# Token halves of the xproj result stacked on partitions 0–63 and 64–127, with the dt projection done in pairs of channel blocks on 64-row PE tiles

A Trainium2 kernel in raw Bass, reviewed for correctness before it was run.

## The reference

~~~python
import numpy as np
import jax
import jax.numpy as jnp
def _softmax(x, axis=-1):
    return jax.nn.softmax(x, axis=axis)
def _gelu(x):
    return jax.nn.gelu(x, approximate=True)
def _silu(x):
    return jax.nn.silu(x)
def _sigmoid(x):
    return jax.nn.sigmoid(x)
def _layernorm(x, axis=-1, eps=1e-05):
    m = jnp.mean(x, axis=axis, keepdims=True)
    v = jnp.var(x, axis=axis, keepdims=True)
    return (x - m) / jnp.sqrt(v + eps)
def _scatter_add(tgt, idx, src, axis=0):
    return tgt.at[idx].add(src)
def _segment_sum(src, seg, n):
    return jax.ops.segment_sum(src, seg, n)
kernel_name = 'mk_seq_postln_d1_jaxref_r4_10acc4'
def setup_inputs(seed: int=0):
    np.random.seed(seed)
    _w = jnp.asarray
    def _L0_attn_setup():
        import jax, jax.numpy as jnp
        import numpy as np
        D_MODEL = 256
        D_STATE = 16
        D_CONV = 4
        EXPAND = 2
        D_INNER = EXPAND * D_MODEL
        DT_RANK = D_MODEL // 16
        BATCH = 4
        SEQ = 512
        key = jax.random.key(seed)
        ks = jax.random.split(key, 9)
        s = lambda k, shape, sc: jax.random.normal(k, shape, jnp.float32) * sc
        x = s(ks[0], (BATCH, SEQ, D_MODEL), 1.0)
        W_in = s(ks[1], (2 * D_INNER, D_MODEL), D_MODEL ** (-0.5))
        conv_w = s(ks[2], (D_INNER, D_CONV), D_CONV ** (-0.5))
        conv_b = s(ks[3], (D_INNER,), 0.02)
        W_xproj = s(ks[4], (DT_RANK + 2 * D_STATE, D_INNER), D_INNER ** (-0.5))
        W_dt = s(ks[5], (D_INNER, DT_RANK), DT_RANK ** (-0.5))
        b_dt = jax.random.uniform(ks[6], (D_INNER,), jnp.float32, -4.0, -1.0)
        A_log = jnp.log(jnp.tile(jnp.arange(1, D_STATE + 1, dtype=jnp.float32), (D_INNER, 1)))
        D_skip = jnp.ones((D_INNER,), jnp.float32)
        W_out = s(ks[7], (D_MODEL, D_INNER), D_INNER ** (-0.5))
        return dict(x=x, W_in=W_in, conv_w=conv_w, conv_b=conv_b, W_xproj=W_xproj, W_dt=W_dt, b_dt=b_dt, A_log=A_log, D_skip=D_skip, W_out=W_out)
    _L0_attn_in = _L0_attn_setup()
    def _L0_ffn_setup():
        import jax, jax.numpy as jnp
        import numpy as np
        DIM = 256
        HIDDEN = 768
        SCALE = 1.0 / 127.0
        def _dequant(w_int, dtype):
            return w_int.astype(dtype) * jnp.asarray(SCALE, dtype)
        key = jax.random.key(seed)
        k_x, k_g, k_u, k_d = jax.random.split(key, 4)
        x = jax.random.normal(k_x, (4, 512, DIM), dtype=jnp.float32)
        w_gate = jax.random.randint(k_g, (HIDDEN, DIM), -127, 128, dtype=jnp.int32)
        w_up = jax.random.randint(k_u, (HIDDEN, DIM), -127, 128, dtype=jnp.int32)
        w_down = jax.random.randint(k_d, (DIM, HIDDEN), -127, 128, dtype=jnp.int32)
        return {'x': x, 'w_gate': w_gate, 'w_up': w_up, 'w_down': w_down}
    _L0_ffn_in = _L0_ffn_setup()
    _d = {'L0_attn_x': _L0_attn_in['x'], 'L0_attn_W_in': _L0_attn_in['W_in'], 'L0_attn_conv_w': _L0_attn_in['conv_w'], 'L0_attn_conv_b': _L0_attn_in['conv_b'], 'L0_attn_W_xproj': _L0_attn_in['W_xproj'], 'L0_attn_W_dt': _L0_attn_in['W_dt'], 'L0_attn_b_dt': _L0_attn_in['b_dt'], 'L0_attn_A_log': _L0_attn_in['A_log'], 'L0_attn_D_skip': _L0_attn_in['D_skip'], 'L0_attn_W_out': _L0_attn_in['W_out'], 'L0_ffn_w_gate': _L0_ffn_in['w_gate'], 'L0_ffn_w_up': _L0_ffn_in['w_up'], 'L0_ffn_w_down': _L0_ffn_in['w_down']}
    _x0 = _d['L0_attn_x']
    _d['L0_attn_x'] = jax.random.normal(jax.random.fold_in(jax.random.key(seed), 1), (8, 1024, 256), dtype=_x0.dtype)
    del _x0
    return _d
def reference(L0_attn_x, L0_attn_W_in, L0_attn_conv_w, L0_attn_conv_b, L0_attn_W_xproj, L0_attn_W_dt, L0_attn_b_dt, L0_attn_A_log, L0_attn_D_skip, L0_attn_W_out, L0_ffn_w_gate, L0_ffn_w_up, L0_ffn_w_down):
    def _L0_attn_ref(x, W_in, conv_w, conv_b, W_xproj, W_dt, b_dt, A_log, D_skip, W_out):
        import jax, jax.numpy as jnp
        import numpy as np
        D_MODEL = 256
        D_STATE = 16
        D_CONV = 4
        EXPAND = 2
        D_INNER = EXPAND * D_MODEL
        DT_RANK = D_MODEL // 16
        BATCH = 4
        SEQ = 512
        silu = jax.nn.silu
        xz = jnp.einsum('bld,ed->ble', x, W_in)
        xi, z = jnp.split(xz, 2, axis=-1)
        K = conv_w.shape[1]
        L = xi.shape[1]
        xpad = jnp.pad(xi, ((0, 0), (K - 1, 0), (0, 0)))
        xc = sum((xpad[:, k:k + L, :] * conv_w[:, k] for k in range(K)))
        u = silu(xc + conv_b)
        dbl = jnp.einsum('blc,ec->ble', u, W_xproj)
        dt = jax.nn.softplus(jnp.einsum('blr,cr->blc', dbl[..., :DT_RANK], W_dt) + b_dt)
        Bs = dbl[..., DT_RANK:DT_RANK + D_STATE]
        Cs = dbl[..., DT_RANK + D_STATE:]
        A = -jnp.exp(A_log)
        def step(h, inp):
            dt_t, B_t, C_t, u_t = inp
            dA = jnp.exp(dt_t[:, :, None] * A)
            h = h * dA + (dt_t * u_t)[:, :, None] * B_t[:, None, :]
            y = jnp.einsum('bcs,bs->bc', h, C_t)
            return (h, y)
        h0 = jnp.zeros((x.shape[0], D_INNER, D_STATE), x.dtype)
        xs = (jnp.swapaxes(dt, 0, 1), jnp.swapaxes(Bs, 0, 1), jnp.swapaxes(Cs, 0, 1), jnp.swapaxes(u, 0, 1))
        _, ys = jax.lax.scan(step, h0, xs)
        y = jnp.swapaxes(ys, 0, 1) + u * D_skip
        y = y * silu(z)
        return jnp.einsum('blc,dc->bld', y, W_out)
    def _L0_ffn_ref(x, w_gate, w_up, w_down):
        import jax, jax.numpy as jnp
        import numpy as np
        DIM = 256
        HIDDEN = 768
        SCALE = 1.0 / 127.0
        def _dequant(w_int, dtype):
            return w_int.astype(dtype) * jnp.asarray(SCALE, dtype)
        wg = _dequant(w_gate, x.dtype)
        wu = _dequant(w_up, x.dtype)
        wd = _dequant(w_down, x.dtype)
        gate = jnp.einsum('bsd,hd->bsh', x, wg)
        up = jnp.einsum('bsd,hd->bsh', x, wu)
        h = jax.nn.silu(gate) * up
        return jnp.einsum('bsh,dh->bsd', h, wd)
    x = L0_attn_x
    x = _layernorm(x + _L0_attn_ref(x, L0_attn_W_in, L0_attn_conv_w, L0_attn_conv_b, L0_attn_W_xproj, L0_attn_W_dt, L0_attn_b_dt, L0_attn_A_log, L0_attn_D_skip, L0_attn_W_out), axis=-1)
    x = _layernorm(x + _L0_ffn_ref(x, L0_ffn_w_gate, L0_ffn_w_up, L0_ffn_w_down), axis=-1)
    return x
_drawn_inputs = setup_inputs
def setup_inputs(seed=0):
    import zlib
    import numpy as np
    out = dict(_drawn_inputs(seed))
    spreads = {'L0_attn_D_skip': (1.0, 0.2)}
    factors = {'L0_attn_conv_b': 4.852}
    for name, (base, spread) in spreads.items():
        noise = np.random.default_rng([zlib.crc32(name.encode()), seed]).standard_normal(out[name].shape)
        drawn = base * np.exp(spread * noise) if base else spread * noise
        out[name] = jnp.asarray(drawn.astype(out[name].dtype))
    for name, factor in factors.items():
        out[name] = (out[name] * factor).astype(out[name].dtype)
    return out
~~~

## The kernel before

This version passed the check below.

Parts that the change does not touch are left out, as marked.

~~~python
from contextlib import ExitStack
import concourse.bass as bass
from concourse import mybir
P = 128
T = 512
TB = T // P
TS = 32
HTS = 8
DECAYS = 3
HS = 3
DM = 256
DI = 512
CB = DI // P
N = 16
R = 16
KW = 4
HD = 768
HB = HD // P
DH = DM // P
EPS = 1e-5
QUADS = CB * N // 4
LAPS = -(-QUADS // HS)
STEPS = CB * N
EXP_LN_SET = "natural_log_exp_and_others"
ALU = mybir.AluOpType
ACT = mybir.ActivationFunctionType
F32 = mybir.dt.float32
I32 = mybir.dt.int32
PE_SIDE = {
    (0, 1): [("sum", 14)], (0, 2): [("xi", 0)], (0, 3): [("xi", 1)], (1, 1): [("xi", 2)], (1, 2): [("sum", 15)],
    (1, 3): [("z", 0)], (2, 1): [("xi", 3), ("turn", 3)], (2, 3): [("sum", 0), ("z", 1), ("out", 0)],
    (3, 1): [("sum", 1)], (3, 3): [("z", 2)], (4, 1): [("z", 3)], (4, 2): [("out", 1)], (4, 3): [("sum", 2)],
    (5, 1): [("xproj", 0), ("sum", 3)], (5, 3): [("turn", 0)], (6, 1): [("sum", 4)],
    (6, 2): [("x1T", 0), ("x1T", 1)], (6, 3): [("dt", 0)], (7, 1): [("sum", 5)], (7, 2): [("dt", 1)],
    (7, 3): [("gate", 0)], (8, 1): [("sum", 6), ("dt", 2), ("dt", 3)], (8, 2): [("gate", 1)],
    (8, 3): [("gate", 2), ("up", 0)], (9, 0): [("up", 1)], (9, 1): [("sum", 7)], (9, 3): [("up", 2)],
    (10, 1): [("gate", 3), ("turn", 1), ("sum", 8)], (10, 3): [("gate", 4)], (11, 1): [("up", 3)],
    (11, 3): [("up", 4)], (12, 1): [("sum", 9), ("sum", 10)], (12, 3): [("gate", 5)], (13, 1): [("up", 5)],
    (13, 3): [("sum", 11)], (14, 1): [("turn", 2)], (14, 2): [("down", 0)], (15, 0): [("sum", 12)],
    (15, 1): [("down", 1)], (15, 3): [("sum", 13)],
}
ACT_SIDE = {
    (0, 0): [("hT", 60), ("log", 1)], (0, 1): [("hT", 61)], (0, 2): [("xi", 0), ("hT", 62), ("hT", 63)],
    (0, 3): [("xi", 1), ("hT", 0), ("hT", 1)], (1, 0): [("xi", 2)], (1, 2): [("hT", 2), ("hT", 3)],
    (2, 0): [("z", 0), ("y", 3), ("hT", 4), ("hT", 5)], (2, 1): [("xi", 3)], (2, 3): [("norm", 1)],
    (3, 1): [("hT", 6)], (3, 2): [("hT", 7), ("z", 1)], (4, 0): [("hT", 8), ("hT", 9)],
    (4, 1): [("hT", 10), ("hT", 11)],
    (4, 3): [("z", 2), ("hT", 12), ("u", 0), ("sz", 0), ("sz", 1), ("z", 3), ("sz", 2), ("hT", 13), ("hT", 14), ("u", 1), ("sz", 3), ("u", 2), ("u", 3), ("hT", 15)],
    (5, 0): [("hT", 16)], (5, 1): [("hT", 17)], (5, 2): [("xproj", 0), ("y", 0), ("hT", 18)],
    (6, 0): [("hT", 19), ("hT", 20), ("norm", 0)], (6, 1): [("hT", 21), ("x1T", 0), ("hT", 22), ("hT", 23)],
    (6, 2): [("x1T", 1), ("hT", 24)], (7, 0): [("hT", 25), ("bias", 0)],
    (7, 1): [("bias", 1), ("hT", 26), ("hT", 27)], (7, 3): [("tanh", 0), ("hT", 28), ("bias", 2)],
    (8, 0): [("hT", 29)], (8, 1): [("bias", 3), ("hT", 30), ("tanh", 1), ("hT", 31)], (8, 3): [("tanh", 2)],
# ... lines 54 to 61 left out
DVE_SIDE = {
# ... lines 63 to 71 left out
POOL_SIDE = {
# ... lines 73 to 76 left out
RING = 2
DENSE = [
    ("xi", 0), ("xi", 1), ("xi", 2), ("z", 0), ("xi", 3), ("turn", 3), ("z", 1), ("out", 0), ("z", 2), ("z", 3),
    ("out", 1), ("xproj", 0), ("turn", 0), ("x1T", 0), ("x1T", 1), ("dt", 0), ("dt", 1), ("gate", 0), ("dt", 2),
    ("dt", 3), ("gate", 1), ("gate", 2), ("up", 0), ("up", 1), ("up", 2), ("gate", 3), ("turn", 1), ("gate", 4),
    ("up", 3), ("up", 4), ("gate", 5), ("up", 5), ("turn", 2), ("down", 0), ("down", 1), ("pass", 0),
]
HEAD = ("xi", "xproj", "dt")
TAIL = ("out", "x1T", "gate", "up", "down")
# ... lines 86 to 118 left out
def in_chunk(item, kind):
    what, i = item
    if what == "pass":
        return False
    if what in TAIL or item == ("turn", CB - 1):
        return kind != "first"
    return kind != "end" and (what not in HEAD or kind != "last")
def one_round_back(what, i, kind, kind_of_previous):
    at, chunks = DENSE.index((what, i)) - RING, 0
    while True:
        if at < 0:
            at, chunks, kind = at + len(DENSE), chunks - 1, kind_of_previous
        if chunks < -1 or kind is None:
            return None
        if in_chunk(DENSE[at], kind):
            return DENSE[at], chunks
        at -= RING
def mamba_ffn(nc, x, xT, W_inT, conv_w, conv_b, W_xT, W_dtT, b_dt, A_log, D_skip, W_outT,
              w_gT, w_uT, w_dT, out):
    ROWS = x.shape[0] // (2 * T)
    bc_dram = nc.dram_tensor("bc_scratch", [2 * N, T], F32, kind="Internal").ap()
    with ExitStack() as ctx:
        def sb(name, shape, dt=F32):
            return ctx.enter_context(nc.sbuf_tensor(name, shape, dt))
        def pb(name):
            return ctx.enter_context(nc.psum_tensor(name, [P, 512], F32))
        def sem(name):
            return ctx.enter_context(nc.semaphore(name))
        w_in = sb("w_in", [P, DH, 2 * DI])
        w_x = sb("w_x", [P, CB, R + 2 * N])
        w_dt = sb("w_dt", [P, DI])
        w_out = sb("w_out", [P, CB, DM])
        w_g = sb("w_g", [P, DH, HD])
        w_u = sb("w_u", [P, DH, HD])
        w_d = sb("w_d", [P, HB, DM])
        cw = sb("cw", [P, CB, KW])
        cbias = sb("cbias", [P, CB])
        bdt = sb("bdt", [P, CB])
        dsk = sb("dsk", [P, CB])
        a_neg = sb("a_neg", [P, CB, N])
        ident = sb("ident", [P, P])
        of_token = sb("of_token", [P, TS])
        half_neg = sb("half_neg", [P, TB])
        eps = sb("eps", [P, TB])
        minus = sb("minus", [P, TB])
        spare = sb("spare", [P, 1])
        xt = sb("xt", [P, 2, DH, T])
        res = sb("res", [P, TB, DM])
        xi = sb("xi", [P, CB, KW - 1 + T])
        acc = sb("acc", [P, CB, T])
        u = sb("u", [P, 2, CB, T])
        dt = sb("dt", [P, CB, T])
        dtu = sb("dtu", [P, CB, T])
        sz = sb("sz", [P, CB, T])
        b_all = sb("b_all", [P, N, T])
        c_col = sb("c_col", [P, 4, N])
        diag_c = sb("diag_c", [P, 4, N, TS])
        dbl = sb("dbl", [P, T])
        drive = sb("drive", [P, 4, 2, T])
        h = sb("h", [P, HS, T + LAPS, 4])
        hT = sb("hT", [P, HTS, T])
        yt = sb("yt", [P, T])
        yg = sb("yg", [P, CB, T])
        hid = sb("hid", [P, HB - CB, T])
        stats = sb("stats", [P, 2, TB, 6])
        mv = sb("mv", [P, 2, TB, 2])
        var = sb("var", [P, 2, TB])
        rstd = sb("rstd", [P, 2, TB])
        shift = sb("shift", [P, 2, TB])
        spare_g = sb("spare_g", [P, TB])
        tp = [pb(f"tp{i}") for i in range(2)]
        yb = pb("yb")
        ring = [pb(f"ring{i}") for i in range(RING)]
        decay = [pb(f"decay{i}") for i in range(DECAYS)]
        def hidden_block(m):
            return xi[:, m, KW - 1:] if m < CB else hid[:, m - CB, :]
        def bank(what, i):
            return ring[ring_slot(what, i)]
        l_in = sem("l_in"); l_cv = sem("l_cv"); l_w = sem("l_w"); l_xt = [sem("l_xt0"), sem("l_xt1")]; l_res = sem("l_res")
        st_bc = sem("st_bc"); l_c = sem("l_c"); l_b = [sem(f"l_b{g}") for g in range(4)]
        st_out = sem("st_out")
        p_t = sem("p_t"); p_y = sem("p_y"); p_xi = sem("p_xi"); p_z = sem("p_z"); p_x = sem("p_x")
        p_dt = sem("p_dt"); p_turn = sem("p_turn"); p_out = sem("p_out"); p_x1T = sem("p_x1T")
        p_gate = sem("p_gate"); p_up = sem("p_up"); p_down = sem("p_down")
        a_da = sem("a_da"); a_ev = sem("a_ev"); a_xi = sem("a_xi"); a_u = sem("a_u"); a_z = sem("a_z")
        a_sz = sem("a_sz"); a_xb = sem("a_xb"); a_dbl = sem("a_dbl"); a_e = sem("a_e"); a_ln = sem("a_ln")
        a_y = sem("a_y"); a_x1T = sem("a_x1T"); a_th = sem("a_th"); a_x1 = sem("a_x1"); a_o = sem("a_o"); a_set = sem("a_set")
        v_h = sem("v_h"); v_y = sem("v_y"); v_conv = sem("v_conv"); v_mn = sem("v_mn"); v_dt = sem("v_dt")
        v_r1 = sem("v_r1"); v_s1 = sem("v_s1"); v_gs = sem("v_gs")
        v_hid = sem("v_hid"); v_r2 = sem("v_r2"); v_s2 = sem("v_s2"); v_set = sem("v_set")
        g_set = sem("g_set"); g_zero = sem("g_zero"); g_dr = sem("g_dr"); g_dc = sem("g_dc"); g_y = sem("g_y")
        g_head = sem("g_head"); g_dtu = sem("g_dtu")
        g_n = [sem("g_n1"), sem("g_n2")]
        conv_loads = [
            (cw[:, :, :], conv_w.rearrange("(a p) n -> p a n", p=P)),
            (cbias[:, :], conv_b),
        ]
        loads = [
            (w_x[:, :, :], W_xT.rearrange("(a p) n -> p a n", p=P)),
            (w_dt[0:R, :], W_dtT),
            (bdt[:, :], b_dt),
            (a_neg[:, :, :], A_log.rearrange("(a p) n -> p a n", p=P)),
            (dsk[:, :], D_skip),
            (w_out[:, :, :], W_outT.rearrange("(a p) n -> p a n", p=P)),
            (w_g[:, :, :].bitcast(I32), w_gT.rearrange("(a p) n -> p a n", p=P)),
            (w_u[:, :, :].bitcast(I32), w_uT.rearrange("(a p) n -> p a n", p=P)),
            (w_d[:, :, :].bitcast(I32), w_dT.rearrange("(a p) n -> p a n", p=P)),
        ]
        ALL_LOADED = 16 * (1 + len(loads))
        SETUP_V = 4
        block = ctx.enter_context(nc.Block())
        @block.sync
        def _(eng):
            def load_xt(k):
                eng.dma_start(xt[:, k.parity, :, :],
                              xT[:, bass.ds(k.tokens(), T)].rearrange("(a p) t -> p a t", p=P))\
                   .then_inc(l_xt[k.parity], 16)
            def spread_bc(k, b_first=False):
                wait(eng, a_dbl, k.count(2, 2))
                eng.dma_start(bc_dram, dbl[R:R + 2 * N, :]).then_inc(st_bc, 16)
                wait(eng, st_bc, k.count(16, 16))
                if b_first:
                    for g in range(4):
                        load_b(g)
                for n in range(N):
                    g, s = n // 4, n % 4
                    eng.dma_start(c_col[s:P - 3 + s:4, g, :], bc_dram[N + n, :].rearrange("(b t) -> t b", t=TS),
                                  allow_slow_non_contiguous=True).then_inc(l_c, 16)
            def load_b(g):
                src = bc_dram[4 * g:4 * g + 4, :].rearrange("(o n) t -> o n t", o=1)
                eng.dma_start(b_all[:, 4 * g:4 * g + 4, :], src.to_broadcast([P, 4, T]))\
                   .then_inc(l_b[g], 16)
            def store(k):
                wait(eng, a_o, k.count(4, 4))
                eng.dma_start(out[bass.ds(k.tokens(), T), :].rearrange("(a p) d -> p a d", p=P),
                              res[:, :, :]).then_inc(st_out, 16)
            def load_res(k):
                wait(eng, st_out, k.count(16, 0))
                eng.dma_start(res[:, :, :],
                              x[bass.ds(k.tokens(), T), :].rearrange("(a p) d -> p a d", p=P))\
                   .then_inc(l_res, 16)
            def chunk(k, tail, head, more, late=True):
                if late:
                    store(k + -2)
# ... lines 263 to 276 left out
            load_xt(Chunk(0, 0))
            for half in (slice(0, DI), slice(DI, 2 * DI)):
                eng.dma_start(w_in[:, :, half], W_inT[:, half].rearrange("(a p) n -> p a n", p=P))\
                   .then_inc(l_in if half.start == 0 else l_w, 16)
                if half.start == 0:
                    for dst, src in conv_loads:
                        eng.dma_start(dst, src).then_inc(l_cv, 16)
            eng.wait_ge(g_zero, 2)
            for dst, src in loads:
                eng.dma_start(dst, src).then_inc(l_w, 16)
            load_xt(Chunk(0, 1))
            spread_bc(Chunk(0, 0), b_first=True)
            for half in range(2):
                chunk(Chunk(0, half), half == 1, True, True, False)
            with eng.Fori(1, ROWS - 1) as row:
                for half in range(2):
                    chunk(Chunk(row, half), True, True, True)
            for half in range(2):
                chunk(Chunk(ROWS - 1, half), True, half == 0, False)
            kl = Chunk(ROWS - 1, 1)
            store(kl + -1)
            load_res(kl)
            store(kl)
            eng.wait_ge(st_out, 2 * ROWS * 16)
        @block.gpsimd
        def _(eng):
            tt = nc.gpsimd.tensor_tensor
            def drive_unit(k, j):
                cb, n = j // 8, 2 * (j % 8)
# ... lines 306 to 323 left out
            def heads(k):
                wait(eng, v_conv, k.count(12, 0))
                tt(spare_g[:, :], eps[:, :], minus[:, :], ALU.mult)
                if k.parity:
                    nc.gpsimd.tensor_copy(xi[:, :, 0:KW - 1], xi[:, :, T:T + KW - 1]).then_inc(g_head, 1)
                else:
                    nc.gpsimd.memset(xi[:, :, 0:KW - 1], 0.0).then_inc(g_head, 1)
            def dt_times_u(k, half):
                two = slice(2 * half, 2 * half + 2)
                wait(eng, v_dt, k.count(2, half + 1))
                wait(eng, g_dr, k.count(32, -32 + 16 * (half + 1)))
                tt(dtu[:, two, :], dt[:, two, :], u[:, k.parity, two, :], ALU.mult).then_inc(g_dtu, 1)
            def scale_and_shift(k, norm):
                wait(eng, (v_s1, v_s2)[norm], k.count(8, 8))
# ... lines 338 to 344 left out
            def side(k, q, j, tail, head, late, first):
                for what, i in POOL_SIDE.get((q, j), []):
# ... lines 347 to 355 left out
                    if what == "diag" and i > 0 and not first:
                        diagonals(k, i)
                    if what == "heads" and head:
                        heads(k + 2)
                    if what == "dtu":
                        if i == 0 and head:
                            dt_times_u(k + 1, 0)
                        if i == 1:
                            dt_times_u(k, 1)
            def chunk(k, tail, head, late=True, first=False):
                side(k, 0, -1, tail, head, late, first)
                for q in range(QUADS):
                    for j in range(2):
                        drive_unit(k, 2 * q + j)
                        side(k, q, j, tail, head, late, first)
                        if first and q in (1, 2):
                            diagonals(k, 2 * q + j - 2)
            nc.gpsimd.memset(w_dt[:, :], 0.0).then_inc(g_zero, 1)
            nc.gpsimd.memset(dbl[:, :], 0.0).then_inc(g_zero, 1)
            nc.gpsimd.memset(ident[:, :], 0.0).then_inc(g_set, 1)
            nc.gpsimd.memset(half_neg[:, :], -0.5).then_inc(g_set, 1)
            nc.gpsimd.memset(eps[:, :], EPS).then_inc(g_set, 1)
            nc.gpsimd.memset(minus[:, :], -1.0).then_inc(g_set, 1)
            nc.gpsimd.memset(of_token[:, :], 1.0).then_inc(g_set, 1)
            eng.wait_ge(g_set, 5)
            nc.gpsimd.affine_select(out=ident[:, :], in_=ident[:, :], compare_op=ALU.not_equal, fill=1.0,
                                    base=0, pattern=[[-1, P]], channel_multiplier=1).then_inc(g_set, 1)
            eng.wait_ge(g_set, 6)
            for base, sign in ((0, 1), (3, -1)):
                nc.gpsimd.affine_select(out=of_token[:, :], in_=of_token[:, :], compare_op=ALU.is_ge,
                                        fill=0.0, base=base, pattern=[[-4 * sign, TS]],
                                        channel_multiplier=sign).then_inc(g_set, 1)
                eng.wait_ge(g_set, 7 if sign > 0 else 8)
            k0 = Chunk(0, 0)
            heads(k0)
            heads(k0 + 1)
            dt_times_u(k0, 0)
            for half in range(2):
                chunk(Chunk(0, half), half == 1, True, False, half == 0)
            with eng.Fori(1, ROWS - 1) as row:
                for half in range(2):
                    chunk(Chunk(row, half), True, True)
            for half in range(2):
                chunk(Chunk(ROWS - 1, half), True, half == 0)
            kl = Chunk(ROWS - 1, 1)
            scale_and_shift(kl + -1, 1)
# ... lines 402 to 405 left out
        def _(eng):
            act = nc.scalar.activation
            def decay_step(k, i):
                cb, n = i // N, i % N
                wait(eng, v_h, k.count(STEPS, decay_before(k.parity, i) + 1))
                if i % 32 == 0:
                    wait(eng, v_dt, k.count(2, i // 32 + 1))
                act(decay[decay_slot(k.parity, i)][:, :], dt[:, cb, :], ACT.Exp,
                    scale=a_neg[:, cb, n:n + 1]).then_inc(a_da, 1)
            def evacuate(k, g):
                wait(eng, p_t, k.count(64, g + 1))
                wait(eng, p_y, k.count(64, g - HTS + 1))
                act(hT[:, g % HTS, :], tp[g % 2][:, :], ACT.Copy).then_inc(a_ev, 1)
            def copy_xi(k, cb):
                wait(eng, p_xi, k.count(4, cb + 1))
                wait(eng, g_head, k.count(1, 1))
                wait(eng, v_dt, k.count(2, -1 + cb // 2))
                if cb == 0:
                    wait(eng, p_down, k.count(2, -4))
                act(acc[:, cb, :], bank("xi", cb)[:, :], ACT.Identity, scale=cw[:, cb, KW - 1:KW],
                    bias=cbias[:, cb:cb + 1]).then_inc(a_xi, 1)
                act(xi[:, cb, KW - 1:], bank("xi", cb)[:, :], ACT.Copy).then_inc(a_xi, 1)
            def copy_z(k, cb):
                wait(eng, p_z, k.count(4, cb + 1))
                wait(eng, g_y, k.count(4, cb - 3))
                act(sz[:, cb, :], bank("z", cb)[:, :], ACT.Copy).then_inc(a_z, 1)
            def copy_y(k, cb):
                wait(eng, p_y, k.count(64, 16 * (cb + 1)))
                wait(eng, p_turn, k.count(4, cb))
                act(yt[:, :], yb[:, :], ACT.Copy).then_inc(a_y, 1)
            def silu_u(k, cb):
                wait(eng, v_conv, k.count(12, 3 * (cb + 1)))
                wait(eng, v_y, k.count(4, -4))
                act(u[:, k.parity, cb, :], acc[:, cb, :], ACT.Silu).then_inc(a_u, 1)
            def silu_z(k, cb):
                eng.wait_ge(a_z, k.count(4, cb + 1))
                act(sz[:, cb, :], sz[:, cb, :], ACT.Silu).then_inc(a_sz, 1)
            def copy_dbl(k):
                wait(eng, p_x, k.count(1, 1))
                wait(eng, st_bc, k.count(16, 0))
                for b in range(2):
                    act(dbl[0:R + 2 * N, b * T // 2:(b + 1) * T // 2], bank("xproj", 0)[b * P // 2:b * P // 2 + R + 2 * N, 0:T // 2],
                        ACT.Copy).then_inc(a_dbl, 1)
            def add_bias(k, cb):
                wait(eng, p_dt, k.count(4, cb + 1))
                act(acc[:, cb, :], bank("dt", cb)[:, :], ACT.Identity, bias=bdt[:, cb:cb + 1]).then_inc(a_xb, 1)
            def softplus_log(k, half):
                two = dt[:, 2 * half:2 * half + 2, :]
                wait(eng, v_mn, k.count(2, half + 1))
                act(two, two, ACT.Exp).then_inc(a_e, 1)
                eng.wait_ge(a_e, k.count(2, half + 1))
                act(two, two, ACT.Ln, bias=1.0).then_inc(a_ln, 1)
            def copy_x1T(k, dh):
                wait(eng, p_x1T, k.count(2, dh + 1))
                act(xt[:, (k.parity + 1) % 2, dh, :], bank("x1T", dh)[:, :], ACT.Copy).then_inc(a_x1T, 1)
            def normalise(k, norm, done):
                wait(eng, g_n[norm], k.count(4, 4))
                for tb in range(TB):
                    act(res[:, tb, :], res[:, tb, :], ACT.Identity, scale=rstd[:, norm, tb:tb + 1],
                        bias=shift[:, norm, tb:tb + 1]).then_inc(done, 1)
            def tanh_gate(k, m, more):
                wait(eng, p_gate, k.count(6, m + 1))
                if m == 0 and more:
                    wait(eng, g_head, (k + 3).count(1, 1))
                act(hidden_block(m), bank("gate", m)[:, :], ACT.Tanh, scale=0.5).then_inc(a_th, 1)
            def side(k, q, j, tail, head, late, first):
                for what, i in ACT_SIDE.get((q, j), []):
# ... lines 473 to 483 left out
                    if what == "sz":
                        silu_z(k, i)
                    if what == "xproj" and head:
                        copy_dbl(k + 1)
                    if what == "bias" and head:
# ... lines 489 to 499 left out
                    if what == "norm" and (late if i else tail):
                        normalise(k + (-2 if i else -1), i, (a_x1, a_o)[i])
                    if what == "x1T" and tail:
                        copy_x1T(k + -1, i)
                    if what == "tanh" and tail:
                        tanh_gate(k + -1, i, head)
            def chunk(k, tail, head, late=True, first=False):
                side(k, 0, -1, tail, head, late, first)
                for q in range(QUADS):
# ... lines 509 to 523 left out
            eng.wait_ge(l_w, ALL_LOADED)
            act(a_neg[:, :, :], a_neg[:, :, :], ACT.Exp).then_inc(a_set, 1)
            for cb in range(CB):
                add_bias(k0, cb)
# ... lines 528 to 531 left out
            for half in range(2):
                chunk(Chunk(0, half), half == 1, True, False, half == 0)
            with eng.Fori(1, ROWS - 1) as row:
                for half in range(2):
                    chunk(Chunk(row, half), True, True)
            for half in range(2):
                chunk(Chunk(ROWS - 1, half), True, half == 0)
            kl = Chunk(ROWS - 1, 1)
            for g in range(60, 64):
# ... lines 541 to 550 left out
        def _(eng):
# ... lines 552 to 584 left out
            def clamp(k, half):
                two = slice(2 * half, 2 * half + 2)
                wait(eng, a_xb, k.count(4, 2 * half + 2))
                wait(eng, a_da, k.count(STEPS, -STEPS + 32 * (half + 1)))
                ts(dt[:, two, :], acc[:, two, :], 40.0, None, ALU.min).then_inc(v_mn, 1)
            def softplus_max(k, half):
                two = slice(2 * half, 2 * half + 2)
                wait(eng, a_ln, k.count(2, half + 1))
                tt(dt[:, two, :], acc[:, two, :], dt[:, two, :], ALU.max).then_inc(v_dt, 1)
            def add_and_stats(k, i, norm, ready, what, done, stat):
                wait(eng, ready, k.count(2, i + 1))
                if norm == 0 and i == 0:
                    wait(eng, l_res, k.count(16, 16))
                two = res[:, 2 * i:2 * i + 2, :]
                tt(two, bank(what, i)[:, :].rearrange("p (a d) -> p a d", a=2), two, ALU.add).then_inc(done, 1)
                eng.wait_ge(done, k.count(2, i + 1))
                for tb in (2 * i, 2 * i + 1):
# ... lines 602 to 606 left out
            def gate_silu(k, m):
                wait(eng, a_th, k.count(6, m + 1))
                stt(hidden_block(m), hidden_block(m), 1.0, bank("gate", m)[:, :], ALU.add, ALU.mult).then_inc(v_gs, 1)
            def hidden(k, m):
                wait(eng, p_up, k.count(6, m + 1))
                eng.wait_ge(v_gs, k.count(6, m + 1))
                tt(hidden_block(m), bank("up", m)[:, :], hidden_block(m), ALU.mult).then_inc(v_hid, 1)
            def rest_of_layer(k, what, i):
                if what == "r1":
# ... lines 616 to 663 left out
            for half in range(2):
                chunk(Chunk(0, half), half == 1, True, half == 0)
            with eng.Fori(1, ROWS - 1) as row:
                for half in range(2):
                    chunk(Chunk(row, half), True, True)
            for half in range(2):
                chunk(Chunk(ROWS - 1, half), True, half == 0)
            kl = Chunk(ROWS - 1, 1)
            add_skip(kl, CB - 1)
# ... lines 673 to 676 left out
        def _(eng):
            mm = nc.tensor.matmul
            def transposes(k, g):
                q, f = g // 4, g % 4
# ... lines 681 to 683 left out
                for b in range(4):
                    t0 = h_offset(k.parity, q) + (4 * f + b) * TS
                    last = nc.tensor.transpose(tp[g % 2][:, b * P:(b + 1) * P],
                                               h[:, h_slot(k.parity, q), t0:t0 + TS, :].rearrange("p t s -> p (t s)"),
                                               ident[:, :])
                last.then_inc(p_t, 1)
            def sum_states(k, g):
                q, f = g // 4, g % 4
                if g % 16 == 0:
                    wait(eng, a_y, k.count(4, g // 16))
                if g < 16 and f == 0:
                    wait(eng, g_dc, k.count(4, q + 1))
                wait(eng, a_ev, k.count(64, g + 1))
                for b in range(4):
                    last = mm(yb[b * TS:(b + 1) * TS, f * P:(f + 1) * P], diag_c[:, q % 4, 4 * f + b, :],
                              hT[:, g % HTS, b * P:(b + 1) * P], start=g % 16 == 0, stop=q % 4 == 3,
                              skip_group_check=True)
                last.then_inc(p_y, 1)
            def product(bank, pairs, done):
                for i, (lhsT, rhs) in enumerate(pairs):
                    last = mm(bank, lhsT, rhs, start=i == 0, stop=i == len(pairs) - 1)
                last.then_inc(done, 1)
            def left(k, what, n):
                evacuated = {
                    "xi": (a_xi, (k + 1).count(8, 2 * n + 2)),
                    "z": (a_z, k.count(4, n + 1)),
                    "xproj": (a_dbl, (k + 1).count(2, 2)),
                    "dt": (a_xb, (k + 1).count(4, n + 1)),
                    "turn": (v_y, (k if n < CB - 1 else k + -1).count(4, n + 1)),
                    "out": (v_r1, (k + -1).count(2, n + 1)),
                    "x1T": (a_x1T, (k + -1).count(2, n + 1)),
                    "gate": (v_gs, (k + -1).count(6, n + 1)),
                    "up": (v_hid, (k + -1).count(6, n + 1)),
                    "down": (v_r2, (k + -1).count(2, n + 1)),
                }
                wait(eng, *evacuated[what])
            def room(k, what, i, kind, kind_of_previous):
                found = one_round_back(what, i, kind, kind_of_previous)
                if found is not None:
                    left(k + found[1], *found[0])
            def in_xi(k, cb):
                if cb == 0:
                    wait(eng, l_xt[k.parity], k.row * 16 + (k.half // 2 + 1) * 16)
                product(bank("xi", cb)[:, :], [(w_in[:, d, cb * P:(cb + 1) * P], xt[:, k.parity, d, :])
                                               for d in range(DH)], p_xi)
            def in_z(k, cb):
                product(bank("z", cb)[:, :], [(w_in[:, d, DI + cb * P:DI + (cb + 1) * P], xt[:, k.parity, d, :])
                                              for d in range(DH)], p_z)
            def x_proj(k):
                wait(eng, a_u, k.count(4, 4))
                wait(eng, g_dc, k.count(4, 0))
                for c in range(CB):
                    for b in range(2):
                        last = mm(bank("xproj", 0)[b * P // 2:b * P // 2 + R + 2 * N, 0:T // 2], w_x[:, c, :],
                                  u[:, k.parity, c, b * T // 2:(b + 1) * T // 2],
                                  start=c == 0, stop=c == CB - 1)
                last.then_inc(p_x, 1)
            def dt_proj(k, cb):
                if cb == 0:
                    wait(eng, a_dbl, k.count(2, 2))
                product(bank("dt", cb)[:, :], [(w_dt[:, cb * P:(cb + 1) * P], dbl[:, :])], p_dt)
            def turn_y(k, cb):
                wait(eng, a_y, k.count(4, cb + 1))
                for tb in range(TB):
                    last = nc.tensor.transpose(bank("turn", cb)[:, tb * P:(tb + 1) * P],
                                               yt[:, tb * P:(tb + 1) * P], ident[:, :])
                last.then_inc(p_turn, 1)
            def out_proj(k, i):
                if i == 0:
                    wait(eng, g_y, k.count(4, 4))
                for half in range(2):
                    tb = 2 * i + half
                    for c in range(CB):
                        last = mm(bank("out", i)[:, half * DM:(half + 1) * DM], yg[:, c, tb * P:(tb + 1) * P],
                                  w_out[:, c, :], start=c == 0, stop=c == CB - 1)
                last.then_inc(p_out, 1)
            def turn_x1(k, dh):
                wait(eng, a_x1, k.count(4, 4))
                for tb in range(TB):
                    last = nc.tensor.transpose(bank("x1T", dh)[:, tb * P:(tb + 1) * P],
                                               res[:, tb, dh * P:(dh + 1) * P], ident[:, :])
                last.then_inc(p_x1T, 1)
            def gate_up(k, m, weight, to, done):
                if m == 0:
                    wait(eng, a_x1T, k.count(2, 2))
                x1 = xt[:, (k.parity + 1) % 2, :, :]
                product(to[:, :], [(weight[:, d, m * P:(m + 1) * P], x1[:, d, :])
                                   for d in range(DH)], done)
            def down(k, i):
                if i == 0:
                    wait(eng, v_hid, k.count(6, 6))
                for half in range(2):
                    tb = 2 * i + half
                    for m in range(HB):
                        last = mm(bank("down", i)[:, half * DM:(half + 1) * DM],
                                  hidden_block(m)[:, tb * P:(tb + 1) * P],
                                  w_d[:, m, :], start=m == 0, stop=m == HB - 1)
                last.then_inc(p_down, 1)
            def dense(k, what, i):
                if what == "xi":
                    in_xi(k + 1, i)
                if what == "z":
                    in_z(k, i)
                if what == "xproj":
                    x_proj(k + 1)
                if what == "dt":
                    dt_proj(k + 1, i)
                if what == "turn":
                    turn_y(k if i < CB - 1 else k + -1, i)
                if what == "out":
                    out_proj(k + -1, i)
                if what == "x1T":
                    turn_x1(k + -1, i)
                if what == "gate":
                    gate_up(k + -1, i, w_g, bank("gate", i), p_gate)
                if what == "up":
                    gate_up(k + -1, i, w_u, bank("up", i), p_up)
                if what == "down":
                    down(k + -1, i)
            def side(k, q, j, kind, kind_of_previous):
                for what, i in PE_SIDE.get((q, j), []):
                    if what == "sum":
                        of = k if i < QUADS - 2 else k + -1
                        if of is k or kind != "first":
                            for g in range(4 * i, 4 * i + 4):
                                sum_states(of, g)
                    elif in_chunk((what, i), kind):
                        room(k, what, i, kind, kind_of_previous)
# ... lines 812 to 824 left out
            for what, i in [item for item in DENSE if item[0] in HEAD]:
                if what == "xproj":
                    eng.wait_ge(l_w, ALL_LOADED)
                slot = ring_slot(what, i)
# ... lines 829 to 842 left out
            kl = Chunk(ROWS - 1, 1)
            chunk(kl, "last", "steady")
            for g in range(60, 64):
                transposes(kl, g)
            for g in range(4 * (QUADS - 2), 4 * QUADS):
                sum_states(kl, g)
            for what, i in DENSE:
                if in_chunk((what, i), "end"):
                    room(kl + 1, what, i, "end", "last")
                    dense(kl + 1, what, i)
def kernel(L0_attn_x, L0_attn_W_in, L0_attn_conv_w, L0_attn_conv_b, L0_attn_W_xproj, L0_attn_W_dt,
# ... lines 854 to 861 left out
    arrays = {
        "x": x, "xT": x.T, "W_inT": L0_attn_W_in.T, "conv_w": L0_attn_conv_w, "conv_b": columns(L0_attn_conv_b),
        "W_xT": L0_attn_W_xproj.T, "W_dtT": L0_attn_W_dt.T, "b_dt": columns(L0_attn_b_dt), "A_log": L0_attn_A_log,
        "D_skip": columns(L0_attn_D_skip), "W_outT": L0_attn_W_out.T, "w_gT": L0_ffn_w_gate.T,
        "w_uT": L0_ffn_w_up.T, "w_dT": L0_ffn_w_down.T,
# ... lines 867 to 869 left out
    args = [nc.dram_tensor(k, v.shape, mybir.dt.from_np(v.dtype), kind="ExternalInput").ap()
            for k, v in arrays.items()]
    out = nc.dram_tensor("out", x.shape, F32, kind="ExternalOutput").ap()
# ... lines 873 to 876 left out
~~~

## The change

The xproj output of a chunk is kept as two token halves, one on partitions 0–63 and one on 64–127, so a single ScalarE copy of 256 columns evacuates it into a smaller `dbl`. `w_x` is zero-padded to 64 columns, and `w_dt` holds a second copy of its rows at partition 64. The dt projection then contracts over 64 rows, and the two row halves of the PE array work at the same time on different PSUM banks. Channel blocks are handled in pairs, and the banks are swapped between two turns so that both blocks receive both token halves.

~~~diff
--- before.py
+++ after.py
@@ -30,9 +30,9 @@
     (0, 1): [("sum", 14)], (0, 2): [("xi", 0)], (0, 3): [("xi", 1)], (1, 1): [("xi", 2)], (1, 2): [("sum", 15)],
     (1, 3): [("z", 0)], (2, 1): [("xi", 3), ("turn", 3)], (2, 3): [("sum", 0), ("z", 1), ("out", 0)],
     (3, 1): [("sum", 1)], (3, 3): [("z", 2)], (4, 1): [("z", 3)], (4, 2): [("out", 1)], (4, 3): [("sum", 2)],
     (5, 1): [("xproj", 0), ("sum", 3)], (5, 3): [("turn", 0)], (6, 1): [("sum", 4)],
-    (6, 2): [("x1T", 0), ("x1T", 1)], (6, 3): [("dt", 0)], (7, 1): [("sum", 5)], (7, 2): [("dt", 1)],
+    (6, 2): [("x1T", 0), ("x1T", 1)], (6, 3): [("dt", 0), ("dt", 1)], (7, 1): [("sum", 5)],
     (7, 3): [("gate", 0)], (8, 1): [("sum", 6), ("dt", 2), ("dt", 3)], (8, 2): [("gate", 1)],
     (8, 3): [("gate", 2), ("up", 0)], (9, 0): [("up", 1)], (9, 1): [("sum", 7)], (9, 3): [("up", 2)],
     (10, 1): [("gate", 3), ("turn", 1), ("sum", 8)], (10, 3): [("gate", 4)], (11, 1): [("up", 3)],
     (11, 3): [("up", 4)], (12, 1): [("sum", 9), ("sum", 10)], (12, 3): [("gate", 5)], (13, 1): [("up", 5)],
@@ -144,9 +144,9 @@
             return ctx.enter_context(nc.psum_tensor(name, [P, 512], F32))
         def sem(name):
             return ctx.enter_context(nc.semaphore(name))
         w_in = sb("w_in", [P, DH, 2 * DI])
-        w_x = sb("w_x", [P, CB, R + 2 * N])
+        w_x = sb("w_x", [P, CB, P // 2])
         w_dt = sb("w_dt", [P, DI])
         w_out = sb("w_out", [P, CB, DM])
         w_g = sb("w_g", [P, DH, HD])
         w_u = sb("w_u", [P, DH, HD])
@@ -172,9 +172,9 @@
         sz = sb("sz", [P, CB, T])
         b_all = sb("b_all", [P, N, T])
         c_col = sb("c_col", [P, 4, N])
         diag_c = sb("diag_c", [P, 4, N, TS])
-        dbl = sb("dbl", [P, T])
+        dbl = sb("dbl", [P, T // 2])
         drive = sb("drive", [P, 4, 2, T])
         h = sb("h", [P, HS, T + LAPS, 4])
         hT = sb("hT", [P, HTS, T])
         yt = sb("yt", [P, T])
@@ -213,10 +213,11 @@
             (cw[:, :, :], conv_w.rearrange("(a p) n -> p a n", p=P)),
             (cbias[:, :], conv_b),
         ]
         loads = [
-            (w_x[:, :, :], W_xT.rearrange("(a p) n -> p a n", p=P)),
+            (w_x[:, :, 0:R + 2 * N], W_xT.rearrange("(a p) n -> p a n", p=P)),
             (w_dt[0:R, :], W_dtT),
+            (w_dt[P // 2:P // 2 + R, :], W_dtT),
             (bdt[:, :], b_dt),
             (a_neg[:, :, :], A_log.rearrange("(a p) n -> p a n", p=P)),
             (dsk[:, :], D_skip),
             (w_out[:, :, :], W_outT.rearrange("(a p) n -> p a n", p=P)),
@@ -233,11 +234,13 @@
                 eng.dma_start(xt[:, k.parity, :, :],
                               xT[:, bass.ds(k.tokens(), T)].rearrange("(a p) t -> p a t", p=P))\
                    .then_inc(l_xt[k.parity], 16)
             def spread_bc(k, b_first=False):
-                wait(eng, a_dbl, k.count(2, 2))
-                eng.dma_start(bc_dram, dbl[R:R + 2 * N, :]).then_inc(st_bc, 16)
-                wait(eng, st_bc, k.count(16, 16))
+                wait(eng, a_dbl, k.count(1, 1))
+                for b in range(2):
+                    eng.dma_start(bc_dram[:, b * T // 2:(b + 1) * T // 2],
+                                  dbl[b * P // 2 + R:b * P // 2 + R + 2 * N, :]).then_inc(st_bc, 16)
+                wait(eng, st_bc, k.count(32, 32))
                 if b_first:
                     for g in range(4):
                         load_b(g)
                 for n in range(N):
@@ -370,9 +373,9 @@
                         side(k, q, j, tail, head, late, first)
                         if first and q in (1, 2):
                             diagonals(k, 2 * q + j - 2)
             nc.gpsimd.memset(w_dt[:, :], 0.0).then_inc(g_zero, 1)
-            nc.gpsimd.memset(dbl[:, :], 0.0).then_inc(g_zero, 1)
+            nc.gpsimd.memset(w_x[:, :, :], 0.0).then_inc(g_zero, 1)
             nc.gpsimd.memset(ident[:, :], 0.0).then_inc(g_set, 1)
             nc.gpsimd.memset(half_neg[:, :], -0.5).then_inc(g_set, 1)
             nc.gpsimd.memset(eps[:, :], EPS).then_inc(g_set, 1)
             nc.gpsimd.memset(minus[:, :], -1.0).then_inc(g_set, 1)
@@ -441,12 +444,10 @@
                 eng.wait_ge(a_z, k.count(4, cb + 1))
                 act(sz[:, cb, :], sz[:, cb, :], ACT.Silu).then_inc(a_sz, 1)
             def copy_dbl(k):
                 wait(eng, p_x, k.count(1, 1))
-                wait(eng, st_bc, k.count(16, 0))
-                for b in range(2):
-                    act(dbl[0:R + 2 * N, b * T // 2:(b + 1) * T // 2], bank("xproj", 0)[b * P // 2:b * P // 2 + R + 2 * N, 0:T // 2],
-                        ACT.Copy).then_inc(a_dbl, 1)
+                wait(eng, st_bc, k.count(32, 0))
+                act(dbl[:, :], bank("xproj", 0)[:, 0:T // 2], ACT.Copy).then_inc(a_dbl, 1)
             def add_bias(k, cb):
                 wait(eng, p_dt, k.count(4, cb + 1))
                 act(acc[:, cb, :], bank("dt", cb)[:, :], ACT.Identity, bias=bdt[:, cb:cb + 1]).then_inc(a_xb, 1)
             def softplus_log(k, half):
@@ -706,9 +707,9 @@
             def left(k, what, n):
                 evacuated = {
                     "xi": (a_xi, (k + 1).count(8, 2 * n + 2)),
                     "z": (a_z, k.count(4, n + 1)),
-                    "xproj": (a_dbl, (k + 1).count(2, 2)),
+                    "xproj": (a_dbl, (k + 1).count(1, 1)),
                     "dt": (a_xb, (k + 1).count(4, n + 1)),
                     "turn": (v_y, (k if n < CB - 1 else k + -1).count(4, n + 1)),
                     "out": (v_r1, (k + -1).count(2, n + 1)),
                     "x1T": (a_x1T, (k + -1).count(2, n + 1)),
@@ -733,16 +734,24 @@
                 wait(eng, a_u, k.count(4, 4))
                 wait(eng, g_dc, k.count(4, 0))
                 for c in range(CB):
                     for b in range(2):
-                        last = mm(bank("xproj", 0)[b * P // 2:b * P // 2 + R + 2 * N, 0:T // 2], w_x[:, c, :],
+                        last = mm(bank("xproj", 0)[b * P // 2:(b + 1) * P // 2, 0:T // 2], w_x[:, c, :],
                                   u[:, k.parity, c, b * T // 2:(b + 1) * T // 2],
                                   start=c == 0, stop=c == CB - 1)
                 last.then_inc(p_x, 1)
             def dt_proj(k, cb):
                 if cb == 0:
-                    wait(eng, a_dbl, k.count(2, 2))
-                product(bank("dt", cb)[:, :], [(w_dt[:, cb * P:(cb + 1) * P], dbl[:, :])], p_dt)
+                    wait(eng, a_dbl, k.count(1, 1))
+                if cb % 2:
+                    for turn in range(2):
+                        for b in range(2):
+                            of = cb - 1 + (b + turn) % 2
+                            rows = slice(b * P // 2, (b + 1) * P // 2)
+                            last = mm(bank("dt", of)[:, b * T // 2:(b + 1) * T // 2], w_dt[rows, of * P:(of + 1) * P],
+                                      dbl[rows, :], start=True, stop=True)
+                            if turn:
+                                last.then_inc(p_dt, 1)
             def turn_y(k, cb):
                 wait(eng, a_y, k.count(4, cb + 1))
                 for tb in range(TB):
                     last = nc.tensor.transpose(bank("turn", cb)[:, tb * P:(tb + 1) * P],
~~~

## The check

The check is the build for the chip, then a run in the instruction-level simulator with its race detector on. The run must end, and the outputs must be finite and agree with the reference within bounds. The ways it can end:

A. it passes
B. a data race: two accesses to the same memory (SBUF, PSUM or DRAM) that nothing orders, a PSUM bank conflict among them
C. a semaphore race: a wait that different increments can meet, or an increment or clear that is not ordered with a wait and can change what the wait sees
D. deadlock or hang: instructions wait on each other for ever, whether the build finds the cycle, the simulator stops, or the run times out
E. NaN or inf turns up in an output or on the way
F. wrong values: finite, but they differ from the reference by more than the check allows
G. a read of memory that was never written or still holds another tile's data, or an access out of bounds
H. the build refuses the kernel: no space, an operand or instruction that the hardware rules do not allow, or a check of the builder such as low-precision accumulation
I. the chip stops the program with an error

## The review, before the run

**Layout, shapes, initialisation.**
- xproj writes `bank("xproj", 0)[b * P // 2:(b + 1) * P // 2, 0:T // 2]`, which is 64 output partitions from 64 columns of `w_x`. The halves lie in different quadrants, so each half's `start=c == 0` clears only its own bits.
- Columns 48–63 of `w_x` are zeroed by the new memset. The loads follow `eng.wait_ge(g_zero, 2)`, and there are still two `g_zero` increments.
- `dbl` is written in full by one activation, so dropping its memset leaves no unwritten byte.
- `w_dt` rows 16–63 and 80–127 stay zero. The B, C and padding rows of `dbl` therefore add finite zeros.
- `w_dt[rows]` and `dbl[rows]` start at the same partition, 0 or 64. SBUF use falls.

**Semaphores a_dbl, st_bc, l_w.**
- `a_dbl` is now one per chunk, and the visible waits in `spread_bc`, `left` and `dt_proj` all use `count(1, 1)`.
- `st_bc` gets 2 × 16 per chunk. Its waits are `count(32, 32)` and `count(32, 0)`, both full totals.
- `ALL_LOADED` follows `len(loads)`.

**Ring banks.** By position in `DENSE`, dt 0–3 sit at indices 15, 16, 18 and 19. With alternating slots, each pair uses two different banks. `room` runs for both members before the odd call issues any matmul. Each output range is one matmul with `start=True`, so clearing bits under the other half loses no data.

**Deadlock.** At (6,3), dt 1 now waits for x1T 1, which ScalarE copies after hT 23. This is safe if PE issues transposes 23 before that side work. dt 2 now also waits for gate 0's `v_gs`. The DVE table is not shown, so a small risk remains.

**p_dt: the place that deserves the least trust.** For cb = 1 the four matmuls are:
1. turn 0, b 0: of = 0, columns 0–255, no increment.
2. turn 0, b 1: of = 1, columns 256–511, no increment.
3. turn 1, b 0: of = 0 + (0+1)%2 = 1, columns 0–255, `p_dt` becomes 1.
4. turn 1, b 1: of = 0 + (1+1)%2 = 0, columns 256–511, `p_dt` becomes 2.

The first increment therefore completes block 1, and the second completes block 0. The consumer is unchanged: `wait(eng, p_dt, k.count(4, cb + 1))`. `add_bias(k, 0)` wakes at 1 and reads all 512 columns of `bank("dt", 0)`, while matmul 4 may still be writing columns 256–511. Block 1 waits for 2 and is safe. The same inversion hits blocks 2 and 3: `add_bias(k, 2)` needs 3, but its bank is complete only at 4.

Another wait could still cover this.
- In the steady state, `("hT", 25)` precedes `("bias", 0)`. It waits for transpose 25, which PE apparently issues after (6,3), so bias 0 is probably ordered there.
- `("bias", 2)` follows hT 28. With transposes one quad behind, that transpose comes before the dt pair at (8,1), so nothing covers it.
- In the prologue, `for cb in range(CB): add_bias(k0, cb)` follows only `l_w` and the `a_neg` Exp. No later PE instruction is awaited, so the first `add_bias(k0, 0)` is already unordered with matmul 4.

PE program order does not help, because the reader is released by matmul 3, before matmul 4. The Trainium skill's PSUM page says a TensorE write together with a ScalarE read in one bank and quadrant is a collision. Without a detector, stale columns could enter dt.

A second weak point is matmuls 2 and 3, which are adjacent, use different row tiles and write the same bank. The same page warns that row tiles sharing a bank need software ordering.

The stale columns were written earlier by xi 1, so an unwritten read is not the first symptom. The race needs no particular timing and appears before the first steady chunk.

A 5, B 84, C 2, D 4, E 0.5, F 2, G 0.5, H 1.5, I 0.5

Forecast: B

## The result

The version failed with a data race.

~~~text
PsumBankConflict: PSUM bank conflict (core 0): PE WRITE(ring0) and the earlier PE WRITE(ring0) both use PSUM bank 3, partitions 0-31, and nothing orders them: the earlier instruction is PE instruction #18 and engine PE is only synchronized with PE instructions through #16. PSUM collision: two Tensor Engine matmuls from different row tiles (stationary operands at SBUF partitions 64 and 0, tiling mode 64x128) write the same PSUM bank quadrant (partitions 0-127 and 0-127) without ordering. The PE array runs different row tiles of one tiling mode concurrently; on trn2 this is NRT error 1004 (PSUM_COLLISION) at 4 or more fp32 columns per matmul and silently wrong sums at 1-2 columns. Order the two with a semaphore wait, or put them on different banks. (neuron-cc's scheduler fences such pairs, in a pass concourse does not run; Tile serializes the accesses to each PSUM bank.)
Prior Instruction I-6498 :  PE Matmult out=[dt.float32@ring0_set+256:[[512, 128], [1, 256]]] in=[dt.float32@dbl_set+16384:[[256, 64], [1, 256]], dt.float32@w_dt_set+32896:[[512, 64], [1, 128]]] start_tensor_calc=True stop_tensor_calc=True tile_size=(64, 128) tile_position=(64, 0) 
Current Instruction I-6499 :  PE Matmult out=[dt.float32@ring0_set:[[512, 128], [1, 256]]] in=[dt.float32@dbl_set:[[256, 64], [1, 256]], dt.float32@w_dt_set+128:[[512, 64], [1, 128]]] start_tensor_calc=True stop_tensor_calc=True tile_size=(64, 128) tile_position=(0, 0)  update:S[p_dt]++1
~~~

## The repair

A later version passed the same check. Against the failing version:

~~~diff
--- before.py
+++ after.py
@@ -182,19 +182,20 @@
         hid = sb("hid", [P, HB - CB, T])
         stats = sb("stats", [P, 2, TB, 6])
         mv = sb("mv", [P, 2, TB, 2])
         var = sb("var", [P, 2, TB])
         rstd = sb("rstd", [P, 2, TB])
         shift = sb("shift", [P, 2, TB])
         spare_g = sb("spare_g", [P, TB])
         tp = [pb(f"tp{i}") for i in range(2)]
         yb = pb("yb")
-        ring = [pb(f"ring{i}") for i in range(RING)]
+        ring_all = ctx.enter_context(nc.psum_tensor("ring", [P, RING, 512], F32))
+        ring = [ring_all[:, i, :] for i in range(RING)]
         decay = [pb(f"decay{i}") for i in range(DECAYS)]
         def hidden_block(m):
             return xi[:, m, KW - 1:] if m < CB else hid[:, m - CB, :]
         def bank(what, i):
             return ring[ring_slot(what, i)]
         l_in = sem("l_in"); l_cv = sem("l_cv"); l_w = sem("l_w"); l_xt = [sem("l_xt0"), sem("l_xt1")]; l_res = sem("l_res")
         st_bc = sem("st_bc"); l_c = sem("l_c"); l_b = [sem(f"l_b{g}") for g in range(4)]
         st_out = sem("st_out")
         p_t = sem("p_t"); p_y = sem("p_y"); p_xi = sem("p_xi"); p_z = sem("p_z"); p_x = sem("p_x")
@@ -443,19 +444,21 @@
             def silu_z(k, cb):
                 eng.wait_ge(a_z, k.count(4, cb + 1))
                 act(sz[:, cb, :], sz[:, cb, :], ACT.Silu).then_inc(a_sz, 1)
             def copy_dbl(k):
                 wait(eng, p_x, k.count(1, 1))
                 wait(eng, st_bc, k.count(32, 0))
                 act(dbl[:, :], bank("xproj", 0)[:, 0:T // 2], ACT.Copy).then_inc(a_dbl, 1)
             def add_bias(k, cb):
                 wait(eng, p_dt, k.count(4, cb + 1))
-                act(acc[:, cb, :], bank("dt", cb)[:, :], ACT.Identity, bias=bdt[:, cb:cb + 1]).then_inc(a_xb, 1)
+                half = (cb % 2) * T // 2
+                act(acc[:, cb, :].rearrange("p (b t) -> p b t", b=2), ring_all[:, :, half:half + T // 2], ACT.Identity,
+                    bias=bdt[:, cb:cb + 1]).then_inc(a_xb, 1)
             def softplus_log(k, half):
                 two = dt[:, 2 * half:2 * half + 2, :]
                 wait(eng, v_mn, k.count(2, half + 1))
                 act(two, two, ACT.Exp).then_inc(a_e, 1)
                 eng.wait_ge(a_e, k.count(2, half + 1))
                 act(two, two, ACT.Ln, bias=1.0).then_inc(a_ln, 1)
             def copy_x1T(k, dh):
                 wait(eng, p_x1T, k.count(2, dh + 1))
                 act(xt[:, (k.parity + 1) % 2, dh, :], bank("x1T", dh)[:, :], ACT.Copy).then_inc(a_x1T, 1)
@@ -703,19 +706,19 @@
             def product(bank, pairs, done):
                 for i, (lhsT, rhs) in enumerate(pairs):
                     last = mm(bank, lhsT, rhs, start=i == 0, stop=i == len(pairs) - 1)
                 last.then_inc(done, 1)
             def left(k, what, n):
                 evacuated = {
                     "xi": (a_xi, (k + 1).count(8, 2 * n + 2)),
                     "z": (a_z, k.count(4, n + 1)),
                     "xproj": (a_dbl, (k + 1).count(1, 1)),
-                    "dt": (a_xb, (k + 1).count(4, n + 1)),
+                    "dt": (a_xb, (k + 1).count(4, 2 * (n // 2) + 2)),
                     "turn": (v_y, (k if n < CB - 1 else k + -1).count(4, n + 1)),
                     "out": (v_r1, (k + -1).count(2, n + 1)),
                     "x1T": (a_x1T, (k + -1).count(2, n + 1)),
                     "gate": (v_gs, (k + -1).count(6, n + 1)),
                     "up": (v_hid, (k + -1).count(6, n + 1)),
                     "down": (v_r2, (k + -1).count(2, n + 1)),
                 }
                 wait(eng, *evacuated[what])
             def room(k, what, i, kind, kind_of_previous):
@@ -737,26 +740,25 @@
                     for b in range(2):
                         last = mm(bank("xproj", 0)[b * P // 2:(b + 1) * P // 2, 0:T // 2], w_x[:, c, :],
                                   u[:, k.parity, c, b * T // 2:(b + 1) * T // 2],
                                   start=c == 0, stop=c == CB - 1)
                 last.then_inc(p_x, 1)
             def dt_proj(k, cb):
                 if cb == 0:
                     wait(eng, a_dbl, k.count(1, 1))
                 if cb % 2:
-                    for turn in range(2):
+                    for of in (cb - 1, cb):
                         for b in range(2):
-                            of = cb - 1 + (b + turn) % 2
                             rows = slice(b * P // 2, (b + 1) * P // 2)
-                            last = mm(bank("dt", of)[:, b * T // 2:(b + 1) * T // 2], w_dt[rows, of * P:(of + 1) * P],
+                            half = (of % 2) * T // 2
+                            last = mm(ring[b][:, half:half + T // 2], w_dt[rows, of * P:(of + 1) * P],
                                       dbl[rows, :], start=True, stop=True)
-                            if turn:
-                                last.then_inc(p_dt, 1)
+                    last.then_inc(p_dt, 2)
             def turn_y(k, cb):
                 wait(eng, a_y, k.count(4, cb + 1))
                 for tb in range(TB):
                     last = nc.tensor.transpose(bank("turn", cb)[:, tb * P:(tb + 1) * P],
                                                yt[:, tb * P:(tb + 1) * P], ident[:, :])
                 last.then_inc(p_turn, 1)
             def out_proj(k, i):
                 if i == 0:
                     wait(eng, g_y, k.count(4, 4))
~~~

## Which parts matter

Each of these was run through the same check:

- only the part of the repair at lines 191 to 191 (from `ring = [pb(f"ring{i}") for i in range(RING)]`) of the failing version: failed with a data race ("PsumBankConflict: PSUM bank conflict (core 0): PE WRITE(ring) and the earlier PE WRITE(ring) both use PSUM bank 3, partitions 0-31, and nothing orders them: the earlier instruction is PE instruction #18 and engine PE is only synchronized with PE instructions through #16. PSUM collision: two Tensor Engine matmuls from different row tiles (stationary operands at SBUF partitions 64 and 0, tiling mode 64x128) write the same PSUM bank quadrant (partitions 0-127 and 0-127) without ordering. The PE array runs different row tiles of one tiling mode concurrently;")
- only the part of the repair at lines 712 to 712 (from `"dt": (a_xb, (k + 1).count(4, n + 1)),`) of the failing version: failed with a data race, as before
- only the part of the repair at lines 746 to 753 (from `for turn in range(2):`) of the failing version: gave wrong values ("output 0 (8, 1024, 256): relative error 1.207e-01 (under 2e-2 is asked for); farthest at (0, 19, 121): 1.162015438079834 for -2.665153980255127")
- the repair without its part at lines 452 to 452 (from `act(acc[:, cb, :], bank("dt", cb)[:, :], ACT.Identity, bias=bdt[:, cb:`) of the failing version: gave wrong values ("output 0 (8, 1024, 256): relative error 1.207e-01 (under 2e-2 is asked for); farthest at (0, 19, 121): 1.162015438079834 for -2.665153980255127")
- the repair without its part at lines 712 to 712 (from `"dt": (a_xb, (k + 1).count(4, n + 1)),`) of the failing version: failed with a data race ("PsumBankConflict: PSUM bank conflict (core 0): PE WRITE(ring) and the earlier Activation READ(ring) both use PSUM bank 4, partitions 0-31, and nothing orders them: the earlier instruction is Activation instruction #271 and engine PE is only synchronized with Activation instructions through #269. Two engines may not access one 2048-byte PSUM bank within the same 32-partition quadrant at the same time, reads included and whether or not their bytes overlap (here partitions 0-127 on Activation and 0-127 on PE): the bank is one single-ported RAM per partition")
- the repair without its part at lines 746 to 753 (from `for turn in range(2):`) of the failing version: failed with a data race ("PsumBankConflict: PSUM bank conflict (core 0): PE WRITE(ring) and the earlier PE WRITE(ring) both use PSUM bank 3, partitions 0-31, and nothing orders them: the earlier instruction is PE instruction #18 and engine PE is only synchronized with PE instructions through #16. PSUM collision: two Tensor Engine matmuls from different row tiles (stationary operands at SBUF partitions 64 and 0, tiling mode 64x128) write the same PSUM bank quadrant (partitions 0-127 and 0-127) without ordering. The PE array runs different row tiles of one tiling mode concurrently;")

## Why

**The fault.** The new `dt_proj` drives two row tiles of the PE array, SBUF partitions 0–63 and 64–127. It lets each of them write each bank of the pair:

`of = cb - 1 + (b + turn) % 2`

For `cb` = 1 the four matmuls are:

1. turn 0, b 0: row tile 0, bank of dt 0, columns 0–255.
2. turn 0, b 1: row tile 64, bank of dt 1, columns 256–511.
3. turn 1, b 0: row tile 0, bank of dt 1, columns 0–255, first `p_dt` increment.
4. turn 1, b 1: row tile 64, bank of dt 0, columns 256–511.

Within a turn the banks differ. Across the turns they do not. Matmul 3 follows matmul 1 through row tile 0, but no wait stands between it and matmul 2, which may still be streaming through row tile 64 into the same bank. Program order on PE does not keep row tiles apart. Matmul 4 against matmul 1 is the mirror case.

The message names exactly this pair. The earlier instruction writes `ring0_set+256` at tile position (64, 0) from `w_dt_set+32896`, which is 64·512 + 128, so block 1. It has no update. The current one writes `ring0_set` at (0, 0) from `w_dt_set+128`, also block 1, and updates `p_dt`. These are matmuls 2 and 3.

The numbers fit the prologue. Before dt come 4·2 xi matmuls and 4·2 xproj matmuls, which is 16. PE is synchronized through #16 because it waited for `a_dbl`, which follows `p_x`. Matmul 2 is then #18. `tp0`, `tp1` and `yb` precede `ring0`, so it is bank 3.

**The repair.** The cure is the rewritten loop in `dt_proj`. It writes `ring[b]` from row tile `b`, so a bank is only ever written by one row tile within the pair. That removes the overlap itself and does not merely quiet the checker. The first follows from the code, and the runs agree: with that part alone the check reports wrong values and no race, and the repair without it gives the same conflict again.

The loop changes the layout. Bank `b` now holds token half `b` of both blocks, so the other parts must follow:

- `add_bias` has to gather one half from each bank. Without it the run gives wrong values, 1.207e-01.
- `ring_all` makes the two banks one tensor so that one access pattern can span them. Alone it changes nothing.
- `left` must wait for both blocks of the pair, `2 * (n // 2) + 2`, because each `add_bias` now reads both banks. Without it PE overwrites bank 4 while ScalarE may still read it. Alone it leaves the first race.

**A second fault, by the code.** The old loop increments `p_dt` first for block `cb` and then for block `cb - 1`, while `add_bias` counts in block order. So `add_bias(k, 0)` could read its bank under matmul 4. The rewritten loop also removes this with `last.then_inc(p_dt, 2)`. No run isolates this second fault. It cannot show first, because the increment that releases the reader sits on matmul 3, the conflicting matmul.

**Not settled.** Which ring entry reused bank 4 in the run without the `left` part is not shown. By the code gate 0 fits: by `DENSE` order its `room` waits for dt 0, whose old `left` asks for only the first `a_xb` of the chunk. The matmuls of dt 2 and dt 3 come after dt 2's `room`, which already waits for the second. Whether a wait between the two turns would also pass is not run.

## On a chip

It would do harm. The Trainium skill's PSUM page says two TensorE writes from different row tiles of one tiling mode into one bank and quadrant raise error 1004 at four or more fp32 columns, and these matmuls write 256 each; the tool message says the same.

## The review in hindsight

The letter was right, and the reported pair is in the review: "matmuls 2 and 3, which are adjacent, use different row tiles and write the same bank." But it stands there as "a second weak point". The least trust went to the inverted `p_dt` increments, which the code does contain but which no run shows alone.

The ring-bank paragraph closed too early. "With alternating slots, each pair uses two different banks" checks banks per pair, and "clearing bits under the other half loses no data" settles the flags. Neither asks whether two row tiles meet in one bank between turn 0 and turn 1. The review's own table of four matmuls answers that: 2 and 3 share dt 1's bank, 1 and 4 share dt 0's, and no wait separates them.

The order of failure could also be read from the code. `add_bias` is released by the increment on matmul 3, so the PE–PE conflict at matmul 3 must come before any `add_bias` read of the pair's banks. Working the row-tile rule through would have made it the main finding.

## What to carry to other kernels

When a matmul is split into row tiles to run its halves side by side, list for each PSUM bank which row tiles write it. Two different row tiles of one tiling mode in one bank and quadrant need a wait or an explicit drain between them or separate banks, even on disjoint columns and in program order on one engine. Tying each bank of the pair to one row tile removed the conflict here, but the evacuation layout and the bank-reuse waits then had to follow the new placement, so check both.
